# A change to a kernel

A Trainium2 kernel in Tile for eight cores. Each change is traced through the code before it is run; then its result is given, and at the end why.

## The inputs

From the reference program:

~~~python
kernel_name = 'mk_flamingo_gated_d1_seqx_r4_21e41c'
~~~

The reference program's inputs, by name, type and shape, before any split over the cores:

~~~text
x: bfloat16 [8, 256, 512]
ctx_2048: bfloat16 [8, 256, 512]
g_xattn: bfloat16 [1]
g_ffn: bfloat16 [1]
L0_ffn_norm_w: bfloat16 [512]
L0_ffn_gate_w: bfloat16 [16, 512]
L0_ffn_gate_b: bfloat16 [16]
L0_ffn_w1: bfloat16 [16, 1024, 512]
L0_ffn_b1: bfloat16 [16, 1024]
L0_ffn_w2: bfloat16 [16, 512, 512]
L0_ffn_b2: bfloat16 [16, 512]
~~~

## The kernel

This version passes the check below.

~~~python
from concourse import bass, mybir
from concourse.libnrt import PhysicalAddress, get_dma_mask_from_physical, logical_to_physical_core_id
BF = mybir.dt.bfloat16
F32 = mybir.dt.float32
I32 = mybir.dt.int32
U32 = mybir.dt.uint32
ALU = mybir.AluOpType
ACT = mybir.ActivationFunctionType
AX = mybir.AxisListType
GROUP = [list(range(8))]
SILU_CAP = 11.914 / (1.0 + 2.718281828459045 ** -11.914)
def input_shard_spec():
    e8 = ("core_a", "core_b", "hbm")
    return {
        "x": (e8, None, None),
        "ctx_2048": (e8, None, None),
        "L0_ffn_w1": (e8, None, None),
        "L0_ffn_b1": (e8, None),
        "L0_ffn_w2": (e8, None, None),
    }
def kernel(tc, ins, outs):
    nc = tc.nc
    x, ctx = ins["x"], ins["ctx_2048"]
    w1, w2, b1, b2 = ins["L0_ffn_w1"], ins["L0_ffn_w2"], ins["L0_ffn_b1"], ins["L0_ffn_b2"]
    out = outs[0]
    NT = 1024
    DUMP = 512
    t_all = nc.dram_tensor("t_all", [2 * NT, 512], BF)
    dacc = [nc.dram_tensor(f"dacc{b}", [NT + DUMP, 512], BF) for b in range(2)]
    PE = mybir.EngineType.PE
    SYNC = mybir.DependencyInfo(mybir.DependencyClass.Sync, mybir.DependencyReason.DATA)
    NOSYNC = mybir.DependencyInfo(mybir.DependencyClass.NoSync, mybir.DependencyReason.DATA)
    with (
        tc.sbuf_pool(name="const", bufs=1) as cp,
        tc.sbuf_pool(name="work", bufs=2) as wp,
        tc.sbuf_pool(name="wstage", bufs=1) as wsp,
        tc.sbuf_pool(name="moe", bufs=2) as mp,
        tc.psum_pool(name="psmm", bufs=1) as pmm,
    ):
        x_sb = cp.tile([128, 2, 512], BF, name="x_sb")
        c_sb = cp.tile([128, 2, 512], BF, name="c_sb")
        for b in range(2):
            nc.sync.dma_start(out=x_sb[:, b], in_=x[0].rearrange("(p b) f -> p b f", b=2)[:, b])
        nc.scalar.dma_start(out=c_sb[:], in_=ctx[0].rearrange("(p b) f -> p b f", b=2))
        gx = cp.tile([128, 2], BF, name="gx")
        nw4 = cp.tile([4, 128], BF, name="nw4")
        gw = cp.tile([16, 512], BF, name="gw")
        gb = cp.tile([1, 16], BF, name="gb")
        b1r = cp.tile([8, 256], BF, name="b1r")
        b2s = cp.tile([16, 512], BF, name="b2s")
        w1s = wsp.tile([128, 2, 4, 1024], BF, name="w1s")
        w2s = wsp.tile([128, 2, 4, 512], BF, name="w2s")
        nc.scalar.dma_start(out=gx[:, 0:1], in_=ins["g_xattn"][:].unsqueeze(0).to_broadcast([128, 1]))
        nc.scalar.dma_start(out=gx[:, 1:2], in_=ins["g_ffn"][:].unsqueeze(0).to_broadcast([128, 1]))
        nc.sync.dma_start(out=nw4[:], in_=ins["L0_ffn_norm_w"][:].rearrange("(k p) -> k p", p=128))
        nc.sync.dma_start(out=gw[:], in_=ins["L0_ffn_gate_w"][:, :])
        nc.sync.dma_start(out=gb[:], in_=ins["L0_ffn_gate_b"][:].unsqueeze(0))
        nc.sync.dma_start(out=b1r[:], in_=b1[:, :].rearrange("e (c q) -> (e c) q", q=256))
        def load_w1(e, c0, c1):
            return nc.sync.dma_start(out=w1s[:, e, c0:c1], in_=w1[e].rearrange("(c p t) h -> p c (t h)", p=128, t=2)[:, c0:c1])
        def load_w2(e):
            return nc.sync.dma_start(out=w2s[:, e], in_=w2[e].rearrange("(q p) i -> p q i", p=128))
        load_w1(0, 0, 4)
        load_w2(0)
        load_w1(1, 0, 4)
        nc.sync.dma_start(out=b2s[:], in_=b2[:, :])
        NB = 6
        banks = [pmm.tile([128, 512], F32, name=f"mm{i}") for i in range(8)]
        mms, trs = banks[:NB], banks[NB:]
        turn = [0, 0]
        warm = cp.tile([128, 512], BF, name="warm")
        nc.vector.memset(warm[:], 0.5)
        for i in range(8):
            nc.tensor.matmul(banks[i][:], lhsT=warm[:, 0:128], rhs=warm[:], start=True, stop=True)
        def keep_warm(n, data, behind=None):
            bank = next_mm()
            for _ in range(n):
                i = nc.tensor.matmul(bank, lhsT=data[:, 0:128], rhs=data, start=True, stop=True)
                if behind is not None:
                    tc.add_manual_dep(i.ins, behind.ins.name, NOSYNC, reason="order")
        def next_mm():
            turn[0] += 1
            return mms[turn[0] % NB][:]
        def next_tr():
            turn[1] += 1
            return trs[turn[1] % 2][:]
        def next_bf():
            return next_mm().bitcast(BF)
        onesb = cp.tile([128, 128], BF, name="onesb")
        nc.vector.memset(onesb[:], 1.0)
        mhalf = cp.tile([128, 4], F32, name="mhalf")
        nc.vector.memset(mhalf[:], -0.5)
        ident = cp.tile([128, 128], BF, name="ident")
        tri = cp.tile([128, 128], BF, name="tri")
        nc.gpsimd.affine_select(out=ident[:], in_=onesb[:], pattern=[[-1, 128]], compare_op=ALU.is_equal, fill=0.0, base=0, channel_multiplier=1)
        MAGIC = 12582912.0
        tilef = cp.tile([128, 128], BF, name="tilef")
        nc.vector.memset(tilef[:], 1.0 / 128)
        trif = cp.tile([128, 128], BF, name="trif")
        nc.gpsimd.affine_select(out=trif[:], in_=tilef[:], pattern=[[1, 128]], compare_op=ALU.is_gt, fill=0.0, base=0, channel_multiplier=-1)
        tr_ = nc.vector.scalar_tensor_tensor(out=tri[:], in0=ident[:], scalar=64.5 / 128, in1=trif[:], op0=ALU.mult, op1=ALU.add)
        iotf = cp.tile([128, 128], F32, name="iotf")
        nc.gpsimd.iota(iotf[:], pattern=[[1, 128]], base=0, channel_multiplier=0, allow_small_or_imprecise_dtypes=True)
        iota = cp.tile([128, 128], BF, name="iota")
        io_ = nc.vector.tensor_scalar(out=iota[:], in0=iotf[:], scalar1=-1.0 / 128, scalar2=63.5 / 128, op0=ALU.mult, op1=ALU.add)
        hio = cp.tile([128, 8], F32, name="hio")
        nc.gpsimd.iota(hio[:], pattern=[[1, 8]], base=-4095, channel_multiplier=0, allow_small_or_imprecise_dtypes=True)
        hi_ = nc.vector.tensor_scalar(out=hio[:], in0=hio[:], scalar1=MAGIC, scalar2=None, op0=ALU.add)
        vals = cp.tile([128, 2, 2, 8, 3], BF, name="vals")
        for b in range(2):
            nc.gpsimd.iota(vals[:, b, :, :, 0], pattern=[[0, 2], [128, 8]], base=b * NT, channel_multiplier=0, allow_small_or_imprecise_dtypes=True)
            nc.gpsimd.iota(vals[:, b, :, :, 2], pattern=[[0, 2], [0, 8]], base=0, channel_multiplier=1, allow_small_or_imprecise_dtypes=True)
        dump = cp.tile([128, 2, 4], F32, name="dump")
        nc.gpsimd.iota(dump[:], pattern=[[0, 2], [128, 4]], base=NT, channel_multiplier=1, allow_small_or_imprecise_dtypes=True)
        thr = cp.tile([1, 4, 4], F32, name="thr")
        nc.gpsimd.iota(thr[:], pattern=[[0, 4], [128, 4]], base=0, channel_multiplier=0, allow_small_or_imprecise_dtypes=True)
        zero = cp.tile([128, 512], BF, name="zero")
        nc.gpsimd.memset(zero[:], 0.0)
        def order(inst, *befores):
            for o in befores:
                tc.add_manual_dep(inst.ins, o.ins.name, NOSYNC, reason="order")
            return inst
        def clear(b, row, rows, behind):
            zd = nc.sync.dma_start(out=dacc[b][row : row + rows, :].rearrange("(p a) f -> p a f", p=128), in_=zero[:].unsqueeze(1).to_broadcast([128, rows // 128, 512]))
            tc.add_manual_dep(zd.ins, behind.ins.name, SYNC, reason="clear later")
        junk = cp.tile([128, 16], BF, name="junk")
        nc.scalar.activation(out=junk[:], in_=onesb[:, 0:16], func=ACT.Tanh)
        th = cp.tile([128, 2], F32, name="th")
        nc.scalar.activation(out=th[:], in_=gx[:], func=ACT.Tanh)
        thh = cp.tile([128, 1], F32, name="thh")
        nc.scalar.activation(out=thh[:], in_=th[:, 0:1], func=ACT.Copy, scale=0.5)
        st = wp.tile([128, 2, 6], F32, name="stx")
        mvx = wp.tile([128, 2, 2], F32, name="mvx")
        rsx = wp.tile([128, 2], F32, name="rsx")
        vex = wp.tile([128, 2], F32, name="vex")
        q_sb = cp.tile([128, 2, 512], BF, name="q_sb")
        for b in range(2):
            order(nc.vector.bn_stats(out=st[:, b], in_=x_sb[:, b]), *(before if b else (hi_, io_, tr_)))
            nc.vector.bn_aggr(out=mvx[:, b], in_=st[:, b])
            before = (nc.vector.tensor_scalar(out=vex[:, b : b + 1], in0=mvx[:, b, 1:2], scalar1=1e-5, scalar2=None, op0=ALU.add),)
            pw_ = nc.gpsimd.tensor_tensor(out=rsx[:, b : b + 1], in0=vex[:, b : b + 1], in1=mhalf[:, 0:1], op=ALU.pow)
            nc.vector.tensor_scalar(out=q_sb[:, b], in0=x_sb[:, b], scalar1=mvx[:, b, 0:1], scalar2=rsx[:, b : b + 1], op0=ALU.subtract, op1=ALU.mult)
        vt = cp.tile([128, 4, 256], BF, name="vt")
        pvt = next_bf()
        for i in range(4):
            for b in range(2):
                nc.tensor.transpose(pvt[:, i * 256 + b * 128 : i * 256 + b * 128 + 128], c_sb[:, b, i * 128 : i * 128 + 128], ident[:])
        nc.scalar.activation(out=vt[:].rearrange("p a b -> p (a b)"), in_=pvt, func=ACT.Copy, scale=thh[:, 0:1])
        s_sb = cp.tile([128, 4, 512], BF, name="s_sb")
        pss = [next_mm() for i in range(4)]
        for b in range(2):
            for i in range(4):
                qk = nc.tensor.matmul(pss[i], lhsT=q_sb[:, b, i * 128 : i * 128 + 128], rhs=c_sb[:, b], start=b == 0, stop=b == 1)
        for i in range(4):
            tanh = nc.scalar.activation(out=s_sb[:, i], in_=pss[i], func=ACT.Tanh, scale=1.0 / 32.0)
        psmall = next_bf()
        nc.tensor.transpose(psmall[:, 0:4], nw4[:], ident[0:4, 0:4])
        for k in range(4):
            nc.tensor.transpose(psmall[:, 16 + k * 16 : 32 + k * 16], gw[:, k * 128 : k * 128 + 128], ident[0:16, 0:16])
        for tt in range(2):
            nc.tensor.transpose(psmall[:, 96 + tt * 8 : 104 + tt * 8], b1r[:].rearrange("q (p t) -> q t p", t=2)[:, tt], ident[0:8, 0:8])
        nw = cp.tile([128, 4], F32, name="nw")
        order(nc.scalar.activation(out=nw[:], in_=psmall[:, 0:4], func=ACT.Copy), tanh)
        gwt = cp.tile([128, 4, 16], BF, name="gwt")
        for k in range(4):
            nc.scalar.activation(out=gwt[:, k], in_=psmall[:, 16 + k * 16 : 32 + k * 16], func=ACT.Copy, scale=nw[:, k : k + 1])
        b1a = cp.tile([128, 8], F32, name="b1a")
        b1b = cp.tile([128, 8], F32, name="b1b")
        order(nc.scalar.activation(out=b1a[:], in_=psmall[:, 96:104], func=ACT.Copy, scale=1.702), tanh)
        order(nc.scalar.activation(out=b1b[:], in_=psmall[:, 104:112], func=ACT.Copy, bias=1.0), tanh)
        x1 = cp.tile([128, 2, 512], F32, name="x1")
        st1 = wp.tile([128, 2, 6], F32, name="st1")
        mv1 = wp.tile([128, 2, 2], F32, name="mv1")
        vv = wp.tile([128, 2, 2], F32, name="vv")
        rr = wp.tile([128, 2, 2], F32, name="rr")
        t_sb = cp.tile([128, 2, 512], BF, name="t_sb")
        svt = cp.tile([128, 2], F32, name="svt")
        mean1 = cp.tile([128, 2], F32, name="mean1")
        pos_ = []
        for b in range(2):
            po = next_mm()
            order(nc.tensor.matmul(po, lhsT=ident[:], rhs=x_sb[:, b], start=True, stop=False), qk)
            for i in range(4):
                pv = nc.tensor.matmul(po, lhsT=vt[:, i, b * 128 : b * 128 + 128], rhs=s_sb[:, i], start=False, stop=i == 3)
                if b == 1 and i > 0:
                    order(pv, pv0)
            pv0 = pv
            pos_.append(po)
        def normalize(b, stats_after=(), t_after=()):
            order(nc.vector.bn_stats(out=st1[:, b], in_=pos_[b]), *stats_after)
            nc.vector.bn_aggr(out=mv1[:, b], in_=st1[:, b])
            vi = nc.vector.tensor_scalar(out=vv[:, b, 0:1], in0=mv1[:, b, 1:2], scalar1=1.0 + 1e-5, scalar2=1e-10, op0=ALU.mult, op1=ALU.add)
            nc.gpsimd.tensor_tensor(out=rr[:, b, 0:1], in0=vv[:, b, 0:1], in1=mhalf[:, 0:1], op=ALU.pow)
            ti = order(nc.vector.tensor_scalar(out=t_sb[:, b], in0=pos_[b], scalar1=mv1[:, b, 0:1], scalar2=rr[:, b, 0:1], op0=ALU.subtract, op1=ALU.mult), *t_after)
            return vi, ti
        gall = [cp.tile([16, 128], BF, name=f"gall{b}") for b in range(2)]
        gt = [cp.tile([16, 128], BF, name=f"gt{b}") for b in range(2)]
        CW = 256
        delta = [[cp.tile([128, 8, CW], BF, name=f"delta{b}{w}") for w in range(2)] for b in range(2)]
        oall = [[cp.tile([128, 8, CW], BF, name=f"oall{b}{w}") for w in range(2)] for b in range(2)]
        base = cp.tile([128, 2, 512], F32, name="base")
        fin = cp.tile([128, 2, 512], BF, name="fin")
        with tc.collective(
            replica_groups=GROUP, sems=12,
            shared_outs=[t_all[0:NT, :], t_all[NT:, :], gall[0][:], gall[1][:], *[t[:] for g in (delta, oall) for h in g for t in h]],
        ) as cc:
            tt_sb = cp.tile([128, 2, 4, 128], BF, name="tt_sb")
            lg = cp.tile([128, 2, 24], F32, name="lg")
            NEG = -3.0e38
            nc.vector.memset(lg[:], NEG)
            g16 = cp.tile([128, 2, 16], BF, name="g16")
            gsum = wp.tile([128, 2], F32, name="gsum")
            grec = wp.tile([128, 2], F32, name="grec")
            v8 = wp.tile([128, 2, 8], F32, name="v8")
            nv = wp.tile([128, 2], F32, name="nv")
            rp = wp.tile([128, 2, 24], F32, name="rp")
            mk = wp.tile([128, 2, 16], F32, name="mk")
            ex = wp.tile([128, 2, 16], F32, name="ex")
            exm = wp.tile([128, 2, 16], F32, name="exm")
            gbank = {}
            def logits(b):
                gbank[b] = next_mm()
                bank = gbank[b]
                ptt = bank.bitcast(BF)[:, 0:512]
                for k in range(4):
                    nc.tensor.transpose(ptt[:, k * 128 : k * 128 + 128], t_sb[:, b, k * 128 : k * 128 + 128], ident[:])
                nc.vector.tensor_copy(out=tt_sb[:, b].rearrange("p a b -> p (a b)"), in_=ptt)
                plg = bank[:, 256:272]
                for k in range(4):
                    nc.tensor.matmul(plg, lhsT=tt_sb[:, b, k], rhs=gwt[:, k], start=k == 0, stop=False)
                pl = nc.tensor.matmul(plg, lhsT=onesb[0:1, :], rhs=gb[:], start=False, stop=True)
                return pl
            def gate_top(b):
                plg = gbank[b][:, 256:272]
                nc.vector.max(out=v8[:, b], in_=plg)
                nc.vector.tensor_scalar(out=nv[:, b : b + 1], in0=v8[:, b, 0:1], scalar1=-1.0, scalar2=None, op0=ALU.mult)
                nc.vector.tensor_copy(out=lg[:, b, 0:16], in_=plg)
                nc.vector.memset(v8[:, b, 4:8], NEG)
                exi = nc.scalar.activation(out=ex[:, b], in_=plg, func=ACT.Exp, bias=nv[:, b : b + 1])
                nc.vector.match_replace(out=rp[:, b], in_to_replace=v8[:, b], in_values=lg[:, b], imm_value=NEG)
                return exi, nc.vector.tensor_tensor(out=mk[:, b], in0=lg[:, b, 0:16], in1=rp[:, b, 0:16], op=ALU.not_equal)
            def gate_norm(b, before=(), before_pe=(), before_copy=()):
                order(nc.vector.scalar_tensor_tensor(out=exm[:, b], in0=ex[:, b], scalar=1.0, in1=mk[:, b], op0=ALU.mult, op1=ALU.mult, accum_out=gsum[:, b : b + 1]), *before)
                nc.vector.reciprocal(out=grec[:, b : b + 1], in_=gsum[:, b : b + 1])
                nc.vector.tensor_scalar(out=g16[:, b], in0=exm[:, b], scalar1=grec[:, b : b + 1], scalar2=None, op0=ALU.mult)
                pgt = gbank[b].bitcast(BF)[0:16, 640:768]
                pt = order(nc.tensor.transpose(pgt, g16[:, b], ident[:]), *before_pe)
                return order(nc.vector.tensor_copy(out=gt[b][:], in_=pgt), *before_copy), pt
            def send_t(b):
                return cc.remote_dma_broadcast_einops(t_all[b * NT : b * NT + NT, :], t_sb[:, b], remote_sem=cc.sems[b], repeat="R p f -> S (R p) f")
            def send_g(b):
                return cc.remote_dma_broadcast_einops(gall[b][:], gt[b][:], remote_sem=cc.sems[2 + 9 * b], rearrange="R (S e) t -> S (R e) t")
            vi0, _ = normalize(0)
            incs = [send_t(0)]
            pl0 = logits(0)
            exi, _ = gate_top(0)
            gtc, pt0 = gate_norm(0)
            gincs = [send_g(0)]
            _, t1 = normalize(1, (vi0,), (gtc,))
            pl1 = logits(1)
            exi1, mk1 = gate_top(1)
            order(nc.scalar.activation(out=junk[:], in_=ex[:, 1], func=ACT.Silu), exi1)
            incs.append(send_t(1))
            tc.add_manual_dep(load_w2(1).ins, t1.ins.name, SYNC, reason="the tokens first")
            cc.wait_inc(cc.sems[2], gincs[0], acquire=[gall[0][:]])
            cc.wait_inc(cc.sems[0], incs[0], acquire=[t_all[0:NT, :]])
            psv = next_mm()
            for b in range(2):
                for i in range(4):
                    nc.tensor.matmul(psv[:, b : b + 1], lhsT=vt[:, i, b * 128 : b * 128 + 128], rhs=onesb[:, 0:1], start=i == 0, stop=i == 3)
            nc.scalar.activation(out=svt[:], in_=psv[:, 0:2], func=ACT.Copy)
            for b in range(2):
                order(nc.scalar.activation(out=x1[:, b], in_=pos_[b], func=ACT.Identity, bias=svt[:, b : b + 1]), exi)
            w1t = cp.tile([128, 2, 4, 2, 512], BF, name="w1t")
            w2t = cp.tile([128, 2, 4, 512], BF, name="w2t")
            def flip_w1(e, k, behind=None):
                pw = next_tr().bitcast(BF)
                for tt in range(2):
                    for c in range(4):
                        f = nc.tensor.transpose(pw[:, tt * 512 + c * 128 : tt * 512 + c * 128 + 128], w1s[:, e, c, tt * 512 + k * 128 : tt * 512 + k * 128 + 128], ident[:])
                        if behind is not None:
                            tc.add_manual_dep(f.ins, behind.ins.name, NOSYNC, reason="later weights")
                dst = w1t[:, e, k].rearrange("p t i -> p (t i)")
                return nc.scalar.activation(out=dst, in_=pw, func=ACT.Copy, scale=nw[:, k : k + 1])
            def flip_w2(e, k2, behind=None):
                pw = next_tr().bitcast(BF) if e == 0 else next_bf()
                for kk in range(2):
                    for q in range(4):
                        k = k2 * 2 + kk
                        f = nc.tensor.transpose(pw[:, kk * 512 + q * 128 : kk * 512 + q * 128 + 128], w2s[:, e, q, k * 128 : k * 128 + 128], ident[:])
                        if behind is not None:
                            tc.add_manual_dep(f.ins, behind.ins.name, NOSYNC, reason="later weights")
                dst = w2t[:, e, k2 * 2 : k2 * 2 + 2].rearrange("p k d -> p (k d)")
                if e == 1:
                    return nc.vector.tensor_scalar(out=dst, in0=pw, scalar1=1.0 / 1.702, scalar2=None, op0=ALU.mult)
                return nc.scalar.activation(out=dst, in_=pw, func=ACT.Copy, scale=1.0 / 1.702)
            for k in range(4):
                wi = flip_w1(0, k, pv if k < 2 else pl0)
                if k >= 2:
                    order(wi, exi)
            m = cp.tile([128, 2, 8, 2], BF, name="m")
            hr = cp.tile([128, 2, 2, 8], F32, name="hr")
            lo = cp.tile([128, 2, 2, 8], F32, name="lo")
            hi = cp.tile([128, 2, 2, 8], F32, name="hi")
            def marks(b, behind=()):
                pg = next_bf()[:, 0:16]
                mt = order(nc.tensor.transpose(pg, gall[b][:], ident[0:16, 0:16]), *behind)
                pg = pg.rearrange("p (r e) -> p r e", e=2)
                md = nc.vector.tensor_scalar(out=m[:, b], in0=pg, scalar1=0.0, scalar2=None, op0=ALU.is_gt)
                nc.vector.tensor_copy(out=vals[:, b, :, :, 1].rearrange("p e r -> p r e"), in_=pg)
                return mt, md
            def rank(b, then=()):
                pp = next_mm()[:, 0:16].rearrange("p (r e) -> p r e", e=2)
                order(nc.tensor.matmul(pp.rearrange("p r e -> p (r e)"), lhsT=tri[:], rhs=m[:, b].rearrange("p r e -> p (r e)"), start=True, stop=False, skip_group_check=True), *then)
                for r in range(7):
                    pre = nc.tensor.matmul(pp[:, r + 1 : 8], lhsT=tilef[:], rhs=m[:, b, r].unsqueeze(1).to_broadcast([128, 7 - r, 2]), start=False, stop=r == 6, skip_group_check=True)
                hrb, lob, hib = (t[:, b].rearrange("p e r -> p r e") for t in (hr, lo, hi))
                nc.vector.tensor_scalar(out=hrb, in0=pp, scalar1=MAGIC, scalar2=None, op0=ALU.add)
                nc.vector.scalar_tensor_tensor(out=lob, in0=hrb, scalar=-MAGIC, in1=pp, op0=ALU.add, op1=ALU.subtract)
                nc.vector.scalar_tensor_tensor(out=hib, in0=m[:, b], scalar=-4096.0, in1=hrb, op0=ALU.mult, op1=ALU.add)
                return pre
            mt0, md0 = marks(0)
            pre = rank(0)
            gate_norm(1, (md0,), (pre,))
            gincs.append(send_g(1))
            for k in (0, 1, 2):
                flip_w1(1, k, pre)
            amat = cp.tile([128, 2, 2, 8, 128], BF, name="amat")
            hsel = cp.tile([128, 2, 2, 8, 8], BF, name="hsel")
            rmat = cp.tile([128, 2, 2, 8, 3, 8], BF, name="rmat")
            lst = cp.tile([128, 2, 2, 2, 8], F32, name="lst")
            none = cp.tile([128, 2, 2, 8], F32, name="none")
            sidx = cp.tile([128, 2, 2, 8], U32, name="sidx")
            gidx = cp.tile([128, 2, 2, 8], U32, name="gidx")
            def select(b, e, behind=None):
                insts = [nc.vector.tensor_tensor(
                    out=hsel[:, b, e], in0=hio[:].unsqueeze(1).to_broadcast([128, 8, 8]), in1=hi[:, b, e].unsqueeze(2).to_broadcast([128, 8, 8]), op=ALU.is_equal)]
                nc.gpsimd.tensor_tensor(
                    out=rmat[:, b, e], in0=hsel[:, b, e].unsqueeze(2).to_broadcast([128, 8, 3, 8]),
                    in1=vals[:, b, e].unsqueeze(3).to_broadcast([128, 8, 3, 8]), op=ALU.mult)
                for r in range(8):
                    insts.append((nc.gpsimd if (b, e) == (1, 1) else nc.vector).tensor_scalar(out=amat[:, b, e, r], in0=iota[:], scalar1=lo[:, b, e, r : r + 1], scalar2=None, op0=ALU.is_equal))
                if behind is not None:
                    for it in insts:
                        tc.add_manual_dep(it.ins, behind.ins.name, NOSYNC, reason="later list")
                return insts
            def places(b, e):
                pl = next_mm()[:, 0:16]
                for r in range(8):
                    rm = rmat[:, b, e, r].rearrange("p c h -> p (c h)")
                    nc.tensor.matmul(pl, lhsT=amat[:, b, e, r], rhs=rm[:, 0:16], start=r == 0, stop=False, skip_group_check=True)
                    lm = nc.tensor.matmul(pl[:, 0:8], lhsT=amat[:, b, e, r], rhs=rm[:, 16:24], start=False, stop=r == 7, skip_group_check=True)
                last = nc.vector.tensor_copy(out=gidx[:, b, e], in_=pl[:, 0:8])
                nc.vector.tensor_copy(out=lst[:, b, e].rearrange("p c h -> p (c h)"), in_=pl)
                nc.vector.scalar_tensor_tensor(out=none[:, b, e], in0=lst[:, b, e, 1], scalar=0.0, in1=dump[:].rearrange("p a h -> p (a h)"), op0=ALU.is_le, op1=ALU.mult)
                nc.vector.scalar_tensor_tensor(out=sidx[:, b, e], in0=lst[:, b, e, 0], scalar=-float(b * NT), in1=none[:, b, e], op0=ALU.add, op1=ALU.max)
                return last, lm
            a00 = select(0, 0)
            i00, l00 = places(0, 0)
            SEGS = [(0, 0), (0, 1), (1, 0), (1, 1)]
            xgs, gis = {}, []
            def gather(b, e, tiles=range(4)):
                xgs = []
                for ti in tiles:
                    xg = mp.tile([128, 512], BF, name="xg", bufs=8)
                    gi = nc.gpsimd.indirect_dma_start(
                        out=xg[:], out_offset=None, in_=t_all[0 : NT + b * NT, :], in_offset=bass.IndirectOffsetOnAxis(ap=gidx[:, b, e, ti : ti + 1], axis=0))
                    gis.append(gi)
                    xgs.append(xg)
                return xgs
            xgs[0] = gather(*SEGS[0])
            cf = cp.tile([1, 4], F32, name="cf")
            cmx = cp.tile([1, 1], I32, name="cmx")
            extf = cp.tile([1, 18], F32, name="extf")
            exti = cp.tile([1, 18], I32, name="exti")
            def extents(b, *behind):
                ptot = next_mm()[:, 0:2]
                for r in range(8):
                    nc.tensor.matmul(ptot, lhsT=onesb[:], rhs=m[:, b, r], start=r == 0, stop=r == 7, skip_group_check=True)
                own, at = cf[:, b * 2 : b * 2 + 2], b * 9
                order(nc.vector.tensor_copy(out=own, in_=ptot[0:1, :]), *behind)
                ext4 = extf[:, at : at + 8].rearrange("p (a b) -> p a b", b=4)
                nc.vector.tensor_tensor(out=ext4, in0=own.unsqueeze(2).to_broadcast([1, 2, 4]), in1=thr[:, 0:2], op=ALU.is_gt)
                nc.vector.tensor_scalar(out=extf[:, at : at + 8], in0=extf[:, at : at + 8], scalar1=511.0, scalar2=1.0, op0=ALU.mult, op1=ALU.add)
                nc.vector.tensor_scalar(out=ext4[:, :, 0], in0=own, scalar1=1.0, scalar2=512.0, op0=ALU.max, op1=ALU.min)
                src = (0, 13)[b]
                nc.vector.tensor_scalar(out=extf[:, at + 8 : at + 9], in0=extf[:, src : src + 1], scalar1=-256.0, scalar2=1.0, op0=ALU.add, op1=ALU.max)
                nc.vector.tensor_copy(out=exti[:, at : at + 9], in_=extf[:, at : at + 9])
            ENG = {"pe": (nc.tensor, PE), "act": (nc.scalar, mybir.EngineType.Activation), "dve": (nc.vector, mybir.EngineType.DVE)}
            sreg, moves = {}, {}
            def load_extents(idxs):
                for nm, (eng, typ) in ENG.items():
                    regs = nc.values_load_multi_w_load_instructions(
                        exti[0:1, idxs[0] : idxs[-1] + 1], engines=(typ,), min_val=1, max_val=512, skip_runtime_bounds_check_because="clamped to [1, 512] on DVE")[1]
                    use = [i for i in idxs if nm == "pe" or i in (0, 4, 8, 9, 13, 17)]
                    for g in range(0, len(use), 4):
                        ids = use[g : g + 4]
                        for i in ids:
                            sreg[nm, i] = eng.shape_register(i)
                        mv = eng.move_shape([sreg[nm, i] for i in ids], [[(1, regs[i - idxs[0]])] for i in ids])
                        for i in ids:
                            moves[nm, i] = mv
            extents(0, i00)
            select(0, 1)
            cc.wait_inc(cc.sems[11], gincs[1], acquire=[gall[1][:]])
            flip_w1(1, 3, l00)
            mt1, _ = marks(1, (l00,))
            keep_warm(2, amat[:, 0, 0, 0:4].rearrange("p r s -> p (r s)"), mt1)
            next_mm()
            i01, l01 = places(0, 1)
            pre1 = rank(1, (l01,))
            keep_warm(1, amat[:, 0, 1, 0:4].rearrange("p r s -> p (r s)"), pre1)
            load_extents(list(range(9)))
            select(1, 0)
            xts, acts = {}, {}
            x0 = [cp.tile([128, 4, n], BF, name=f"x0{h}") for h, n in enumerate((128, 128, 256))]
            xgs[1] = gather(*SEGS[1])
            for q in range(8):
                clear(0, q * 128, 128, gis[q])
            def after(inst, nm, idx):
                tc.add_manual_dep(inst.ins, moves[nm, idx].ins.name, mybir.DependencyInfo(mybir.DependencyClass.NoSync, mybir.DependencyReason.DATA), reason="shape register")
            def matmul(out, lhsT, rhs, k, idx):
                if idx is None:
                    return nc.tensor.matmul(out, lhsT=lhsT, rhs=rhs, start=k == 0, stop=k == 3)
                else:
                    after(nc.tensor.matmul(out.shape_from_register(sreg["pe", idx]), lhsT=lhsT, rhs=rhs.shape_from_register(sreg["pe", idx]), start=k == 0, stop=k == 3), "pe", idx)
            def flip_tile(xt, xg, ti, on_dve=False):
                pt = next_tr().bitcast(BF)[:, 0:512].rearrange("p (k s) -> p k s", k=4)
                for k in range(4):
                    f = nc.tensor.transpose(pt[:, k], xg[:, k * 128 : k * 128 + 128], ident[:])
                if on_dve:
                    nc.vector.tensor_copy(out=xt[:, :, ti * 128 : ti * 128 + 128], in_=pt)
                else:
                    nc.scalar.activation(out=xt[:, :, ti * 128 : ti * 128 + 128], in_=pt, func=ACT.Copy)
                return f
            def xt_tile():
                return mp.tile([128, 4, 512], BF, name="xt", bufs=2)
            def act_tile():
                return mp.tile([128, 4, 512], BF, name="act", bufs=2)
            gcs = [cp.tile([128, 512], BF, name=f"gc{i}") for i in range(3)]
            bbs = [cp.tile([128, 512], BF, name=f"bb{i}") for i in range(3)]
            for t in gcs + bbs:
                order(nc.gpsimd.memset(t[:], 0.0), pw_)
            gturn = [0]
            def hidden(dst, pab, biases, g, aps_of=None, marks=None):
                gturn[0] += 1
                width = dst.shape[-1]
                gc, bb = gcs[gturn[0] % 3][:, 0:width], bbs[gturn[0] % 3][:, 0:width]
                part = aps_of or (lambda ap, eng: ap)
                i1 = nc.scalar.activation(out=part(g, "act"), in_=part(pab[0], "act"), func=ACT.Silu, scale=1.702, bias=biases[0])
                i2 = nc.vector.tensor_scalar(out=part(bb, "dve"), in0=part(pab[1], "dve"), scalar1=biases[1], scalar2=8.0, op0=ALU.add, op1=ALU.min)
                i3 = nc.vector.tensor_scalar(out=part(gc, "dve"), in0=part(g, "dve"), scalar1=SILU_CAP, scalar2=None, op0=ALU.min)
                if marks is not None:
                    after(i1, "act", marks)
                    after(i2, "dve", marks)
                    after(i3, "dve", marks)
                return nc.vector.scalar_tensor_tensor(out=dst, in0=bb, scalar=-6.0, in1=gc, op0=ALU.max, op1=ALU.mult)
            last_act = [None]
            def mlp1(b, e, xt, act, io, half=None):
                c0, width = (0, 512) if half is None else ((0, 128), (128, 128), (256, 256), (0, 256))[half]
                dyn = half in (None, 2)
                seg = b * 9 + e * 4 if half is None else b * 9 + 8
                x_at = c0 if xt.shape[-1] == 512 else 0
                pab = []
                for tt in range(2):
                    pa = next_mm()[:, 0:width]
                    for k in range(4):
                        mm = matmul(pa, w1t[:, e, k, tt, io * 128 : io * 128 + 128], xt[:, k, x_at : x_at + width], k, seg if dyn else None)
                    pab.append(pa)
                g = mp.tile([128, 512], BF, name="g", bufs=3)[:, 0:width]
                j = e * 4 + io
                last_act[0] = hidden(
                    act[:, io, c0 : c0 + width], pab, (b1a[:, j : j + 1], b1b[:, j : j + 1]), g,
                    (lambda ap, eng: ap.shape_from_register(sreg[eng, seg])) if dyn else None, seg if dyn else None)
                return mm
            def mlp2(b, e, act, tiles, first=0):
                seg = b * 9 + e * 4
                pys = {ti: next_mm() for ti in tiles}
                order = [(ti, k) for ti in tiles for k in range(4)]
                for ti, k in order:
                    matmul(pys[ti], act[:, k, ti * 128 : ti * 128 + 128], w2t[:, e, k], k, seg + ti if ti > 0 else None)
                for ti in tiles:
                    yt = mp.tile([128, 512], BF, name="yt", bufs=4)
                    nc.scalar.activation(out=yt[:], in_=pys[ti], func=ACT.Copy, scale=lst[:, b, e, 1, ti : ti + 1])
                    sc = nc.gpsimd.indirect_dma_start(
                        out=dacc[b][:, :], out_offset=bass.IndirectOffsetOnAxis(ap=sidx[:, b, e, ti : ti + 1], axis=0), in_=yt[:], in_offset=None,
                        compute_op=ALU.add,
                    )
                    key = f"sc{b}{e}"
                    tc.add_to_no_dep_group(key, sc.ins)
                    if ti != first:
                        tc.declare_no_dep(sc.ins, group=key, reason="tiles of one expert scatter to distinct rows")
            def overflow():
                gov = cp.tile([128, 2, 2, 4], U32, name="gov")
                gat = cp.tile([128, 2, 2, 4], F32, name="gat")
                sov = [cp.tile([128, 2, 2, 4], U32, name=f"sov{b}") for b in range(2)]
                for b in range(2):
                    nc.vector.tensor_copy(out=gov[:, :, b], in_=gidx[:, b, :, 4:8])
                    nc.vector.tensor_copy(out=gat[:, :, b], in_=lst[:, b, :, 1, 4:8])
                    nc.vector.tensor_copy(out=sov[b][:, :, b], in_=sidx[:, b, :, 4:8])
                    nc.vector.tensor_copy(out=sov[b][:, :, 1 - b], in_=dump[:])
                flat = lambda t: t[:].rearrange("p e b t -> p (e b t)")
                w1f = w1t[:].rearrange("p e k t i -> p (e k t i)")
                w2f = w2t[:].rearrange("p e k d -> p (e k d)")
                xg = cp.tile([128, 512], BF, name="xgo")
                xt = cp.tile([128, 4, 128], BF, name="xto")
                act = cp.tile([128, 4, 128], BF, name="acto")
                yt = cp.tile([128, 512], BF, name="yto")
                gcol = cp.tile([128, 1], U32, name="gcol")
                scol = [cp.tile([128, 1], U32, name=f"scol{b}") for b in range(2)]
                with tc.For_i(0, 2, 1) as e:
                    with tc.For_i(0, 8, 1) as j:
                        at = bass.ds(e * 8 + j, 1)
                        nc.vector.tensor_copy(out=gcol[:], in_=flat(gov)[:, at])
                        for b in range(2):
                            nc.vector.tensor_copy(out=scol[b][:], in_=flat(sov[b])[:, at])
                        nc.gpsimd.indirect_dma_start(out=xg[:], out_offset=None, in_=t_all[:, :], in_offset=bass.IndirectOffsetOnAxis(ap=gcol[:], axis=0))
                        flip_tile(xt, xg, 0)
                        for io in range(4):
                            pab = []
                            for tt in range(2):
                                pa = next_mm()[:, 0:128]
                                for k in range(4):
                                    nc.tensor.matmul(pa, lhsT=w1f[:, bass.ds(e * 4096 + (k * 1024 + tt * 512 + io * 128), 128)], rhs=xt[:, k], start=k == 0, stop=k == 3)
                                pab.append(pa)
                            g = mp.tile([128, 128], BF, name="go", bufs=1)
                            jo = bass.ds(e * 4 + io, 1)
                            hidden(act[:, io], pab, (b1a[:, jo], b1b[:, jo]), g[:])
                        py = next_mm()
                        for k in range(4):
                            nc.tensor.matmul(py, lhsT=act[:, k], rhs=w2f[:, bass.ds(e * 2048 + k * 512, 512)], start=k == 0, stop=k == 3)
                        nc.scalar.activation(out=yt[:], in_=py, func=ACT.Copy, scale=flat(gat)[:, at])
                        for b in range(2):
                            nc.gpsimd.indirect_dma_start(
                                out=dacc[b][:, :], out_offset=bass.IndirectOffsetOnAxis(ap=scol[b][:], axis=0), in_=yt[:], in_offset=None,
                                compute_op=ALU.add,
                            )
            xincs = {}
            def send(b):
                for w in range(2):
                    xincs[b, w] = cc.remote_dma_broadcast_einops(delta[b][w][:], dacc[b][0:NT, w * CW : w * CW + CW], remote_sem=cc.sems[3 + 2 * b + w], rearrange="R (S p) f -> S p R f")
            def receive(b):
                for w in range(2):
                    cc.wait_inc(cc.sems[3 + 2 * b + w], xincs[b, w], acquire=[delta[b][w][:]], acquire_for_writing=[dacc[b][0:NT, :]])
            def to_rank0(b, w, cols):
                for arm in tc.SwitchCoreId([mybir.EngineType.Pool]):
                    rank = arm.logical % 8
                    dst = PhysicalAddress.from_phys(logical_to_physical_core_id(arm.logical - rank, arm.node_id_4), node_id=arm.node_id_4)
                    masks = [
                        get_dma_mask_from_physical(logical_to_physical_core_id(arm.logical - rank + r, arm.node_id_4), logical_to_physical_core_id(arm.logical - rank, arm.node_id_4))
                        for r in range(8)
                    ]
                    sem = cc.sems[7 + 2 * b + w]
                    cc.remote_dma(oall[b][w][:, rank], fin[:, b, cols], remote_sem=sem, pid=dst.pnc, routing_id=dst.rid, dma_engine_mask=masks[rank])
                    if rank == 0:
                        cc.wait_inc(sem, sum(bin(m).count("1") for m in masks), acquire=[oall[b][w][:]])
            NV = 2
            part4 = cp.tile([128, 4, CW], F32, name="part4")
            part2 = cp.tile([128, 2, CW], F32, name="part2")
            part1 = cp.tile([128, CW], F32, name="part1")
            def piece(b, w, total, rest):
                cols = slice(w * CW, w * CW + CW)
                return nc.vector.scalar_tensor_tensor(out=fin[:, b, cols], in0=total, scalar=th[:, 1:2], in1=rest, op0=ALU.mult, op1=ALU.add)
            def sums0():
                for w in range(2):
                    d = delta[0][w]
                    order(nc.vector.tensor_tensor(out=part4[:], in0=d[:, 0:4], in1=d[:, 4:8], op=ALU.add), last_act[0])
                    nc.vector.tensor_tensor(out=part2[:], in0=part4[:, 0:2], in1=part4[:, 2:4], op=ALU.add)
                    nc.vector.tensor_tensor(out=part1[:], in0=part2[:, 0], in1=part2[:, 1], op=ALU.add)
                    piece(0, w, part1[:], base[:, 0, w * CW : w * CW + CW])
            def sums1(w):
                d = delta[1][w]
                pd = next_mm()[:, 0:CW]
                for r in range(8 - NV):
                    nc.tensor.matmul(pd, lhsT=ident[:], rhs=d[:, r], start=r == 0, stop=r == 7 - NV)
                rest = part2[:, w]
                first = nc.vector.tensor_tensor(out=rest, in0=d[:, 6], in1=d[:, 7], op=ALU.add)
                if w == 1:
                    tc.add_manual_dep(first.ins, done1.ins.name, NOSYNC, reason="first columns first")
                nc.vector.scalar_tensor_tensor(out=rest, in0=rest, scalar=th[:, 1:2], in1=base[:, 1, w * CW : w * CW + CW], op0=ALU.mult, op1=ALU.add)
                return piece(1, w, pd, rest)
            def store(b, w):
                cols = slice(w * CW, w * CW + CW)
                to_rank0(b, w, cols)
                with tc.If(pid == 0):
                    nc.sync.dma_start(out=out[:, :, :].rearrange("r (p b) f -> p b r f", b=2)[:, b, :, cols], in_=oall[b][w][:])
            pid = nc.sync.partition_id()
            def step(s, extra=None, hooks={}):
                acts[s] = act_tile()
                if s + 1 < 4:
                    xts[s + 1] = xt_tile()
                for i in range(4):
                    if s + 1 < 4 and i == 3:
                        flip_tile(xts[s + 1], xgs[s + 1][3], 3)
                    mlp1(*SEGS[s], xts[s], acts[s], i)
                    if s + 1 < 4 and i < 3:
                        flip_tile(xts[s + 1], xgs[s + 1][i], i)
                    if i < 2:
                        mlp2(*SEGS[s - 1], acts[s - 1], [2 * i])
                    if s == 2 and i == 0:
                        check_overflow()
                    if i < 2:
                        mlp2(*SEGS[s - 1], acts[s - 1], [2 * i + 1])
                    if extra:
                        extra.pop(0)()
                    if s == 1 and i < 2:
                        flip_w2(1, i)
                    if i in hooks:
                        hooks[i]()
            acts[0], xts[1] = act_tile(), xt_tile()
            flip_tile(x0[0], xgs[0][0], 0)
            flip_tile(x0[1], xgs[0][1], 0)
            for h in range(3):
                for i in range(4):
                    if h == 2 and i == 3:
                        flip_tile(xts[1], xgs[1][3], 3)
                    mm = mlp1(*SEGS[0], x0[h], acts[0], i, h)
                    if h == 0 and i % 2 == 1:
                        flip_tile(x0[2], xgs[0][2 + i // 2], i // 2)
                    if h in (0, 1) and i == 0:
                        flip_w2(0, h, mm)
                    if h == 1 and i == 1:
                        places(1, 0)
                        cc.wait_inc(cc.sems[1], incs[1], acquire=[t_all[NT:, :]])
                        xgs[2] = gather(*SEGS[2])
                        for q in range(4):
                            clear(1, q * 256, 256, gis[8 + q])
                        for it in select(1, 1):
                            if it.ins.engine == mybir.EngineType.Pool:
                                order(it, gis[11])
                    if h == 2 and i < 3:
                        flip_tile(xts[1], xgs[1][i], i)
            def last_list():
                places(1, 1)
                load_extents(list(range(9, 18)))
                xgs[3] = gather(*SEGS[3])
            def base_scales():
                nc.vector.tensor_scalar(out=vv[:, :, 1], in0=mv1[:, :, 1], scalar1=1e-5, scalar2=None, op0=ALU.add)
                nc.gpsimd.tensor_tensor(out=rr[:, :, 1], in0=vv[:, :, 1], in1=mhalf[:, 0:2], op=ALU.pow)
                nc.vector.tensor_tensor(out=mean1[:], in0=mv1[:, :, 0], in1=svt[:], op=ALU.add)
            ybs = [cp.tile([128, 512], F32, name=f"yb{b}") for b in range(2)]
            def base_y(b):
                nc.vector.tensor_scalar(out=ybs[b][:], in0=x1[:, b], scalar1=mean1[:, b : b + 1], scalar2=rr[:, b, 1:2], op0=ALU.subtract, op1=ALU.mult)
            def base_b2(b):
                pb = next_mm()
                nc.tensor.matmul(pb, lhsT=gt[b][:], rhs=b2s[:], start=True, stop=True)
                nc.vector.tensor_tensor(out=ybs[b][:], in0=ybs[b][:], in1=pb, op=ALU.add)
            def base_x(b):
                nc.vector.scalar_tensor_tensor(out=base[:, b], in0=ybs[b][:], scalar=th[:, 1:2], in1=x1[:, b], op0=ALU.mult, op1=ALU.add)
            base_ops = [base_scales] + [lambda f=f, b=b: f(b) for b in range(2) for f in (base_y, base_b2, base_x)]
            def rest_of_counts():
                extents(1)
                nc.vector.tensor_reduce(out=cmx[:], in_=cf[:], op=ALU.max, axis=AX.X)
            def check_overflow():
                ovf = nc.values_load(cmx[0:1, 0:1], min_val=0, max_val=NT)
                with tc.If(ovf > 512):
                    overflow()
                tc.no_sync_barrier()
            step(1, base_ops, {0: rest_of_counts, 1: last_list})
            step(2, base_ops, {1: lambda: send(0)})
            acts[3] = act_tile()
            for i in range(4):
                mlp1(*SEGS[3], xts[3], acts[3], i, 3)
                if i < 2:
                    mlp2(*SEGS[2], acts[2], [2 * i])
                    mlp2(*SEGS[2], acts[2], [2 * i + 1])
            receive(0)
            for i in range(4):
                mlp1(*SEGS[3], xts[3], acts[3], i, 2)
                if i in (1, 3):
                    mlp2(*SEGS[3], acts[3], [i // 2], 0)
            for ti in (3, 2):
                mlp2(*SEGS[3], acts[3], [ti], 0)
            keep_warm(24, warm[:])
            sums0()
            send(1)
            for w in range(2):
                store(0, w)
            receive(1)
            for w in range(2):
                done1 = sums1(w)
                store(1, w)
~~~

## The check

Each version is built for the chip and then run in the instruction-level simulator with its race detector on. The run must end, and the outputs must be finite and agree with the reference within bounds. A version can fail by a data race, a semaphore race, a deadlock, NaN or inf, wrong values, a read of memory that it has not written, or a refusal by the build. The simulator fills memory that was never written with NaN and refuses most reads of bytes that still belong to an earlier tile. Tile gives a tile its slot at its first write; tiles of one tag take their slots in the order in which the code first writes them, while other ready work may be reordered; a deadlock over slots is found when the kernel is built.

## Change 1, to the kernel above

~~~diff
--- before.py
+++ after.py
@@ -273,7 +273,7 @@
                 order(nc.scalar.activation(out=x1[:, b], in_=pos_[b], func=ACT.Identity, bias=svt[:, b : b + 1]), exi)
             w1t = cp.tile([128, 2, 4, 2, 512], BF, name="w1t")
             w2t = cp.tile([128, 2, 4, 512], BF, name="w2t")
-            def flip_w1(e, k, behind=None):
+            def flip_w1(e, k, behind=None, want_pe=False):
                 pw = next_tr().bitcast(BF)
                 for tt in range(2):
                     for c in range(4):
@@ -281,7 +281,8 @@
                         if behind is not None:
                             tc.add_manual_dep(f.ins, behind.ins.name, NOSYNC, reason="later weights")
                 dst = w1t[:, e, k].rearrange("p t i -> p (t i)")
-                return nc.scalar.activation(out=dst, in_=pw, func=ACT.Copy, scale=nw[:, k : k + 1])
+                wi = nc.scalar.activation(out=dst, in_=pw, func=ACT.Copy, scale=nw[:, k : k + 1])
+                return f if want_pe else wi
             def flip_w2(e, k2, behind=None):
                 pw = next_tr().bitcast(BF) if e == 0 else next_bf()
                 for kk in range(2):
@@ -321,10 +322,11 @@
                 return pre
             mt0, md0 = marks(0)
             pre = rank(0)
-            gate_norm(1, (md0,), (pre,))
+            f10 = flip_w1(1, 0, pre, True)
+            _, pt1 = gate_norm(1, (md0,), (f10,))
             gincs.append(send_g(1))
-            for k in (0, 1, 2):
-                flip_w1(1, k, pre)
+            for k in (1, 2):
+                flip_w1(1, k, pt1)
             amat = cp.tile([128, 2, 2, 8, 128], BF, name="amat")
             hsel = cp.tile([128, 2, 2, 8, 8], BF, name="hsel")
             rmat = cp.tile([128, 2, 2, 8, 3, 8], BF, name="rmat")
@@ -612,8 +614,6 @@
             flip_tile(x0[1], xgs[0][1], 0)
             for h in range(3):
                 for i in range(4):
-                    if h == 2 and i == 3:
-                        flip_tile(xts[1], xgs[1][3], 3)
                     mm = mlp1(*SEGS[0], x0[h], acts[0], i, h)
                     if h == 0 and i % 2 == 1:
                         flip_tile(x0[2], xgs[0][2 + i // 2], i // 2)
@@ -628,8 +628,8 @@
                         for it in select(1, 1):
                             if it.ins.engine == mybir.EngineType.Pool:
                                 order(it, gis[11])
-                    if h == 2 and i < 3:
-                        flip_tile(xts[1], xgs[1][i], i)
+                    if (h, i) in ((1, 2), (1, 3), (2, 0), (2, 1)):
+                        flip_tile(xts[1], xgs[1][4 * h + i - 6], 4 * h + i - 6)
             def last_list():
                 places(1, 1)
                 load_extents(list(range(9, 18)))
~~~

### Trace

1. The diff, hunk by hunk.
   - `flip_w1` gains `want_pe`; with it the function returns `f`, the last transpose, instead of the ScalarE copy `wi`. Buffers: `trs` banks 6 and 7, `w1s`, `w1t`, `nw`.
   - After `pre = rank(0)`: `f10 = flip_w1(1, 0, pre, True)` now precedes `gate_norm(1, (md0,), (f10,))`, which passes `f10` as `before_pe`. Its second result is bound to `pt1`, and `flip_w1(1, k, pt1)` runs for k = 1, 2.
   - The startup loop loses the `h == 2 and i == 3` flip of tile 3 of `xts[1]`.
   - The same loop flips tiles of `xts[1]` at (1,2), (1,3), (2,0), (2,1), index `4 * h + i - 6`.

2. Return values. `f` is assigned in the inner loop, tt = 1, c = 3, so it is bound. The earlier caller `wi = flip_w1(0, k, pv if k < 2 else pl0)` keeps the default and still gets the activation, which `order(wi, exi)` needs. `flip_w1(1, 3, l00)` discards its result. `gate_norm` returns `(order(...tensor_copy...), pt)`, and `order` returns its inst, so `_, pt1` unpacks two values and `pt1` is the transpose.

3. Do the manual edges form a cycle? `order(inst, *befores)` puts `inst` behind each entry. Edges: f10's eight transposes behind `pre`; pt1 behind f10; flips k = 1, 2 behind pt1. pt1 also reads `g16[:, 1]`, made by VectorE from `exm` behind `md0`. `md0` depends on `mt0`, which needs `gall[0]` through `cc.wait_inc(cc.sems[2], ...)`. That wait is for batch 0's gates, sent as `gincs[0]` earlier. Nothing in that chain needs `gall[1]` or f10. No edge returns, and every edge points from later traced to earlier traced instructions.

4. Does f10 wait on something that only follows pt1? f10 reads `w1s[:, 1]`, loaded by `load_w1(1, 0, 4)` near the top on the sync queue, with no dependence on the gates. It writes a `trs` bank whose earlier reader is a `flip_w1(0, k)` copy on ScalarE. Those copies for k = 2, 3 are behind `exi`, the batch 0 exponent. All precede. So pt1 can be delayed by the weight load, but not blocked.

5. Bank rotation of `trs`. `turn[1]` before: `flip_w1(0, k)` for k = 0..3 gives turns 1..4, banks trs[1], [0], [1], [0]. `flip_w1(1, 0)` takes turn 5, trs[1]; k = 1, 2 take 6 and 7, k = 3 takes 8. In the old code the same turns applied, because `gate_norm` calls neither `next_tr` nor `next_mm`. Its bank is `gbank[1]`.

6. Is `gbank[1]` still intact when pt1 writes it? The `mms` rotation: `turn[0]` steps occur in `logits(1)`, then `psv`, `marks(0)`, `rank(0)`: three calls after it, of six banks. The moved f10 uses `trs` only. So `gbank[1]` is not reused before `gate_norm(1)` in trace order, as before. `pgt` at bf16 640:768 is fp32 columns 320:384, apart from `plg` 256:272. A transpose overwrites and clears the bank's bits as the Trainium skill's PSUM page describes, but the logits group has already closed, and nothing further accumulates there.

7. The send. `gincs.append(send_g(1))` still follows `gate_norm(1)`, and `cc.wait_inc(cc.sems[11], gincs[1], ...)` stands later. `send_g(0)` and `send_g(1)` use sems 2 and 11 with increments unchanged. A later transpose merely delays the send; it alters no count.

8. The startup flips. Indices: (1,2): 4+2-6 = 0; (1,3): 1; (2,0): 8-6 = 2; (2,1): 3. All four tiles of `xts[1]` are written once, columns 0:128, 128:256, 256:384, 384:512. Before: i = 0, 1, 2 of h = 2, and tile 3 ahead of i = 3. Coverage is identical.

9. Who fills the sources? `xgs[1] = gather(*SEGS[1])` is traced before the startup loop, so the four `xg` tiles exist and each is read after its gather by tracked dependence. `xts[1]` is allocated by `acts[0], xts[1] = act_tile(), xt_tile()` before the loop, and its first write is now at (1,2). Tag `xt` has bufs=2; the next first write is `xts[2]` in `step(1)`, still later. First-write order is unchanged.

10. Tag `xg`, bufs=8. Tiles 0-3 are `xgs[0]`, 4-7 `xgs[1]`; `xgs[2]`, first written at (1,1), needs the slots of `xgs[0]`. Are all readers of `xgs[0]` already traced?
    - `x0[0]` and `x0[1]` read tiles 0, 1 before the loop; `x0[2]` reads tiles 2, 3 at h = 0, i = 1 and 3.
    - These precede (1,1) and are untouched.
    - `xgs[3]` in `last_list` at step 1, i = 1 reuses `xgs[1]` slots; all its flips now finish even earlier in trace.

    No slot cycle follows.

11. PSUM `trs` turns in the startup loop. Flips before: x0 at four turns and `flip_w2(0, h)` at h = 0, 1. The order of claims changes for the four xts flips: at (1,2) they come after `flip_w2(0, 1, mm)` at (1,0). Each flip writes a full bank, then one ScalarE copy empties it. Could two fills of one bank overlap? The banks are ordinary tiles, so write after read is tracked, and same-bank pairs of engines within a tile are serialised. The total number of turns is the same, so later parity is unchanged too.

12. Does an engine queue deadlock arise at (1,2)? The flip waits on `xgs[1]` gathers on the Pool queue. These are issued after `select(1, 0)` and `i01`'s indices, before `xgs[2]`, `clear(1, ...)` or `select(1, 1)`. The gathers read `t_all[0:NT]`, acquired by the sems[0] wait, so they do not need `cc.wait_inc(cc.sems[1], ...)`. TensorE work after (1,2) is not needed by them: `gidx[:, 0, 1]` comes from `places(0, 1)`, earlier.

13. Does the x0[2] half at h = 2 suffer? `mlp1(..., x0[2], acts[0], i, 2)` reads 256 wide through register seg 8, independent of `xts[1]`. `hidden` writes `acts[0]` columns 256:512. Nothing there changes. `keep_warm` still uses `mt1`, `pre1`, unaffected names; `f10` and `pt1` shadow nothing, since `pt` in `flip_tile` is local.

14. Weighing. Every suspicion closes on trace order and tracked tiles. The riskiest access is pt1's write into `gbank[1]` behind f10, closed by `pw = next_tr()`, which leaves the `mms` rotation untouched, with edges pointing only backwards. The startup flips keep coverage and slot order. The forecast is a pass.

Verdict before the run: it passes the check (chance of passing: 90 in 100).

### Result

The version passed the check.

## Why change 1 passed

A near version read memory that it had not written, or went out of bounds:

~~~text
concourse.bass_interp.WorkerFailure: Worker process crashed during simulation: 6 (exit code 1), 7 (exit code 1), 8 (exit code 1)
Worker 6 raised RuntimeError: Attempt to read data for sbuf tensor xt_700 (id: 115) accessed memory that's partially uninitialized
(The other workers' errors are in this exception's `raised`, and on stderr.)
~~~

From that version to this one:

~~~diff
--- before.py
+++ after.py
@@ -630,5 +630,5 @@
                                 order(it, gis[11])
                     if (h, i) in ((1, 2), (1, 3), (2, 0), (2, 1)):
-                        flip_tile(xts[1], xgs[1][(2 * h + i) % 4], (2 * h + i) % 4)
+                        flip_tile(xts[1], xgs[1][4 * h + i - 6], 4 * h + i - 6)
             def last_list():
                 places(1, 1)
~~~

Every 128-column block of `xts[1]` must be written before `step(1)` reads it. `flip_tile` writes columns `ti * 128 : ti * 128 + 128`. The change drops the separate flip of tile 3 and relies on `4 * h + i - 6`. At (1,2), (1,3), (2,0), (2,1) that gives 0, 1, 2, 3, so columns 0:512 are all filled, each from the matching `xgs[1]` tile. `mlp1` in `step(1)` then reads `xt[:, k, x_at : x_at + width]` with width 512, shortened by the register for seg 4.

The near version's `(2 * h + i) % 4` gives 0, 1, 0, 1. Tiles 2 and 3 are never flipped, and columns 256:512 stay unwritten. Its message, `sbuf tensor xt_700` "partially uninitialized", likely names `xts[1]`, read wherever the extent passes 256; it does not name the reading instruction. Only these index expressions differ between the two versions. The rule that decides comes from the check and the message: bytes of an SBUF tile that were never written must as a rule not be read as a matmul operand. The moved gate transpose is a reordering: the new edges point backwards and `flip_w1` takes banks only through `next_tr()`, which leaves `gbank[1]` alone.

On a chip. No chip run of this version is shown, and a pass in the simulator leaves that open.

The trace in hindsight. The forecast was right. Step 8 decided it, by computing the four indices and the column blocks; step 9 tied them to the gathers. Step 11 is false in "Each flip writes a full bank": `flip_tile` takes `[:, 0:512]` of a bank bitcast to 1024 bf16 elements, which is half a bank, 1024 of 2048 bytes; the tracked write-after-read argument does not need the width. Step 11 is also false in "The order of claims changes for the four xts flips": before and after the change those four claim their `trs` banks last in the loop, after `flip_w2(0, 1, mm)` and in tile order 0 to 3; only their place among the `mlp1` calls moves, and those claim banks through `next_mm()`. The recounts in steps 5, 6, 7 and 10 hold: turns 5 to 8, three `next_mm` calls after `logits(1)`, sem 11, and eight `xg` slots. Step 14 ranked the `gbank[1]` write as riskiest, while the near version broke in the coverage that step 8 had closed. The pass settles the ordering doubts of steps 3, 4 and 12 for the build and the simulator.

To carry over. When tile flips move to other loop trips under a computed index, evaluate the index at every trip and check that it still covers each block the later consumer reads, once and from the matching source.
